# Rescheduled loads and visits of the down-projection weight quantisation in the FFN phase, with schedule tracing

A Trainium2 kernel in raw Bass for eight cores, reviewed for correctness before it was run.

## The reference

~~~python
import numpy as np
import jax
import jax.numpy as jnp
def _softmax(x, axis=-1):
    return jax.nn.softmax(x, axis=axis)
def _gelu(x):
    return jax.nn.gelu(x, approximate=True)
def _silu(x):
    return jax.nn.silu(x)
def _sigmoid(x):
    return jax.nn.sigmoid(x)
def _layernorm(x, axis=-1, eps=1e-5):
    m = jnp.mean(x, axis=axis, keepdims=True)
    v = jnp.var(x, axis=axis, keepdims=True)
    return (x - m) / jnp.sqrt(v + eps)
def _scatter_add(tgt, idx, src, axis=0):
    return tgt.at[idx].add(src)
def _segment_sum(src, seg, n):
    return jax.ops.segment_sum(src, seg, n)
kernel_name = 'mk_prb_d1_jaxref_1024_896dfb'
def setup_inputs(seed: int = 0):
    np.random.seed(seed)
    _w = jnp.asarray
    def _L0_attn_setup():
        import jax, jax.numpy as jnp
        import numpy as np
        D_MODEL = 1024
        B, S = (4, 4096)
        def _linear_scan(x_scan, a):
            def combine(l, r):
                al, xl = l
                ar, xr = r
                return (al * ar, ar * xl + xr)
            _, h = jax.lax.associative_scan(combine, (a, x_scan), axis=1)
            return h
        key = jax.random.key(seed)
        ks = jax.random.split(key, 4)
        scale = 1.0 / np.sqrt(D_MODEL)
        return {'x': jax.random.normal(ks[0], (B, S, D_MODEL), dtype=jnp.float32), 'Wg': jax.random.normal(ks[1], (D_MODEL, D_MODEL), dtype=jnp.float32) * scale, 'bg': jnp.zeros((D_MODEL,), dtype=jnp.float32), 'Wv': jax.random.normal(ks[2], (D_MODEL, D_MODEL), dtype=jnp.float32) * scale, 'bv': jnp.zeros((D_MODEL,), dtype=jnp.float32), 'Wd': jax.random.normal(ks[3], (D_MODEL, D_MODEL), dtype=jnp.float32) * scale, 'bd': jnp.ones((D_MODEL,), dtype=jnp.float32)}
    _L0_attn_in = _L0_attn_setup()
    def _L0_ffn_setup():
        import jax, jax.numpy as jnp
        import numpy as np
        HIDDEN = 1024
        INNER = 4096
        def _weight_quant(w):
            scale = 1.0 / jnp.clip(jnp.mean(jnp.abs(w)), 1e-05)
            wq = jnp.clip(jnp.round(w * scale), -1.0, 1.0) / scale
            return w + jax.lax.stop_gradient(wq - w)
        def _act_quant(x):
            scale = 127.0 / jnp.clip(jnp.max(jnp.abs(x), axis=-1, keepdims=True), 1e-05)
            xq = jnp.clip(jnp.round(x * scale), -128.0, 127.0) / scale
            return x + jax.lax.stop_gradient(xq - x)
        def _bitlinear(x, w):
            return jnp.einsum('bsi,oi->bso', _act_quant(x), _weight_quant(w))
        key = jax.random.key(seed)
        k0, k1, k2, k3 = jax.random.split(key, 4)
        x = jax.random.normal(k0, (4, 2048, HIDDEN), dtype=jnp.float32)
        w_gate = jax.random.normal(k1, (INNER, HIDDEN), dtype=jnp.float32) / np.sqrt(HIDDEN)
        w_up = jax.random.normal(k2, (INNER, HIDDEN), dtype=jnp.float32) / np.sqrt(HIDDEN)
        w_down = jax.random.normal(k3, (HIDDEN, INNER), dtype=jnp.float32) / np.sqrt(INNER)
        return {'x': x, 'w_gate': w_gate, 'w_up': w_up, 'w_down': w_down}
    _L0_ffn_in = _L0_ffn_setup()
    _d = {
        "L0_attn_x": _L0_attn_in["x"],
        "L0_attn_Wg": _L0_attn_in["Wg"],
        "L0_attn_bg": _L0_attn_in["bg"],
        "L0_attn_Wv": _L0_attn_in["Wv"],
        "L0_attn_bv": _L0_attn_in["bv"],
        "L0_attn_Wd": _L0_attn_in["Wd"],
        "L0_attn_bd": _L0_attn_in["bd"],
        "L0_ffn_w_gate": _L0_ffn_in["w_gate"],
        "L0_ffn_w_up": _L0_ffn_in["w_up"],
        "L0_ffn_w_down": _L0_ffn_in["w_down"],
    }
    _x0 = _d["L0_attn_x"]
    _d["L0_attn_x"] = jax.random.normal(jax.random.fold_in(jax.random.key(seed), 1), (8, 4096, 1024), dtype=_x0.dtype)
    del _x0
    return _d
def reference(L0_attn_x, L0_attn_Wg, L0_attn_bg, L0_attn_Wv, L0_attn_bv, L0_attn_Wd, L0_attn_bd, L0_ffn_w_gate, L0_ffn_w_up, L0_ffn_w_down):
    def _L0_attn_ref(x, Wg, bg, Wv, bv, Wd, bd):
        import jax, jax.numpy as jnp
        import numpy as np
        D_MODEL = 1024
        B, S = (4, 4096)
        def _linear_scan(x_scan, a):
            def combine(l, r):
                al, xl = l
                ar, xr = r
                return (al * ar, ar * xl + xr)
            _, h = jax.lax.associative_scan(combine, (a, x_scan), axis=1)
            return h
        g = jnp.einsum('bsd,de->bse', x, Wg) + bg
        v = jnp.einsum('bsd,de->bse', x, Wv) + bv
        d = jnp.einsum('bsd,de->bse', x, Wd) + bd
        x_scan = jax.nn.sigmoid(g) * jnp.tanh(v)
        a = 0.001 + 0.998 * jax.nn.sigmoid(d)
        return _linear_scan(x_scan, a)
    def _L0_ffn_ref(x, w_gate, w_up, w_down):
        import jax, jax.numpy as jnp
        import numpy as np
        HIDDEN = 1024
        INNER = 4096
        def _weight_quant(w):
            scale = 1.0 / jnp.clip(jnp.mean(jnp.abs(w)), 1e-05)
            wq = jnp.clip(jnp.round(w * scale), -1.0, 1.0) / scale
            return w + jax.lax.stop_gradient(wq - w)
        def _act_quant(x):
            scale = 127.0 / jnp.clip(jnp.max(jnp.abs(x), axis=-1, keepdims=True), 1e-05)
            xq = jnp.clip(jnp.round(x * scale), -128.0, 127.0) / scale
            return x + jax.lax.stop_gradient(xq - x)
        def _bitlinear(x, w):
            return jnp.einsum('bsi,oi->bso', _act_quant(x), _weight_quant(w))
        gate = jax.nn.silu(_bitlinear(x, w_gate))
        up = _bitlinear(x, w_up)
        return _bitlinear(gate * up, w_down)
    x = L0_attn_x
    xn = _layernorm(x, axis=-1)
    x = x + _L0_attn_ref(xn, L0_attn_Wg, L0_attn_bg, L0_attn_Wv, L0_attn_bv, L0_attn_Wd, L0_attn_bd) + _L0_ffn_ref(xn, L0_ffn_w_gate, L0_ffn_w_up, L0_ffn_w_down)
    return x
~~~

## The kernel before

This version passed the check below.

~~~python
import numpy as np
import concourse.bass as bass
import concourse.mybir as mybir
from concourse.bass_utils import run_bass_kernel_spmd
from contextlib import ExitStack
F32 = mybir.dt.float32
BF16 = mybir.dt.bfloat16
FP8 = mybir.dt.float8e4
I32 = mybir.dt.int32
I16 = mybir.dt.int16
AF = mybir.ActivationFunctionType
OP = mybir.AluOpType
AX = mybir.AxisListType
MAGIC = 12582912.0
RSQRT_SEED = 1597463007.0
T_TOK = 4096
D = 1024
INNER = 4096
TB = 512
NB = T_TOK // TB
NT = T_TOK // 128
EPS = 1e-5
SB0 = 16512
A0 = SB0
B0 = A0 + 32768
C0 = B0 + 32768
D0 = C0 + 32768
E0 = D0 + 65536
class Sem:
    def __init__(self, name):
        self.name = name
        self.h = None
        self.n = 0
class Line:
    def __init__(self, sem):
        self.sem = sem
        self.code = []
        self.passed = {}
    def need(self, toks):
        for tok in toks:
            if tok is None:
                continue
            sem, val = tok
            if self.passed.get(sem.name, 0) < val:
                self.passed[sem.name] = val
                self.code.append(lambda e, _s=sem, _v=val: e.wait_ge(_s.h, _v))
    def do(self, build, *toks):
        self.need(toks)
        sem = self.sem
        sem.n += 1
        self.code.append(lambda e, _b=build, _s=sem: _b(e).then_inc(_s.h, 1))
        return (sem, sem.n)
    def plain(self, build, *toks):
        self.need(toks)
        self.code.append(lambda e, _b=build: _b(e))
    def dma(self, sem, build, *toks):
        self.need(toks)
        sem.n += 16
        self.code.append(lambda e, _b=build, _s=sem: _b(e).then_inc(_s.h, 16))
        return (sem, sem.n)
    def run(self, e):
        for f in self.code:
            f(e)
def build_program():
    nc = bass.Bass("TRN2", target_bir_lowering=False)
    d_x = nc.dram_tensor("x", [T_TOK, D], F32, kind="ExternalInput").ap()
    d_xT = nc.dram_tensor("xT", [NB, 8, 128, TB], F32, kind="ExternalInput").ap()
    d_wa = nc.dram_tensor("wattn", [24, 2, 128, 512], F32, kind="ExternalInput").ap()
    d_w = [nc.dram_tensor(n, [16, 4, 128, 512], F32, kind="ExternalInput").ap() for n in ("wgate", "wup", "wdown")]
    d_bias = nc.dram_tensor("biasT", [128, 24], F32, kind="ExternalInput").ap()
    d_cst = nc.dram_tensor("consts", [128, 4], F32, kind="ExternalInput").ap()
    d_ident = nc.dram_tensor("ident", [128, 128], F32, kind="ExternalInput").ap()
    d_ones = nc.dram_tensor("ones", [128, 128], F32, kind="ExternalInput").ap()
    d_out = nc.dram_tensor("out", [NB, 8, 128, TB], F32, kind="ExternalOutput").ap()
    d_dp = nc.dram_tensor("scr_dp", [NB, 4, 128], F32, kind="Internal").ap()
    d_hT = nc.dram_tensor("scr_hT", [NB, 8, 128, TB], F32, kind="Internal").ap()
    es = ExitStack()
    def at(name, shape, dt, off):
        return nc.alloc_sbuf_tensor_at(name, shape, dt, offset=off)
    with es:
        Wq = [at("Wgq", [128, 16384 * 2], FP8, A0), at("Wuq", [128, 16384 * 2], FP8, B0),
              at("Wdq", [128, 16384 * 2], FP8, C0)]
        wa_stage = [at(f"wast{j}", [128, 1024], F32, C0 + j * 4096) for j in range(8)]
        Wa = at("Wa", [128, 24 * 1024], BF16, D0)
        xnT = [at(f"xnT{j}", [128, 8, TB], BF16, D0 + 49152 + j * 8192) for j in range(2)]
        qT = [at(f"qT{j}", [128, 32, TB], BF16, D0 + j * 32768) for j in range(2)]
        o = E0
        xs_off = [o, o + 4096]
        o += 8192
        tr = [at(f"tr{j}", [128, 1024], BF16, o + j * 2048) for j in range(3)]
        o += 6144
        xqT_off = o
        xqT = [at(f"xqT{j}", [128, 8, 128], BF16, o + j * 2048) for j in range(2)]
        o += 4096
        hx = [at(f"hx{j}", [128, TB], F32, o + j * 2048) for j in range(4)]
        xt = hx[2:4]
        hx_off = o
        o += 8192
        bc_off = o
        bc = at("bc", [128, TB], F32, o)
        o += 2048
        H_off = o
        H = at("H", [128, INNER], F32, o)
        o += 16384
        xin = [at("xin0", [128, D], F32, xs_off[0]), at("xin1", [128, D], F32, xs_off[1]),
               at("xin2", [128, D], F32, H_off + 8192), at("xin3", [128, D], F32, H_off + 12288)]
        sg = [at("sg0", [128, TB], F32, H_off), at("sg1", [128, TB], F32, H_off + 2048)]
        th = [at("th0", [128, TB], F32, H_off + 4096), at("th1", [128, TB], F32, xqT_off + 2048)]
        sd = [at("sd0", [128, TB], F32, H_off + 6144), at("sd1", [128, TB], F32, bc_off)]
        slot_at = [C0 + j * 8192 for j in range(4)] + [B0 + j * 8192 for j in range(4)]
        slot_at += [D0 + 32768 + j * 8192 for j in range(4)]
        slot32 = [at(f"slot{j}", [128, 2048], F32, a) for j, a in enumerate(slot_at)]
        low16 = [t[:].bitcast(I16).rearrange("p (n two) -> p n two", two=2)[:, :, 0] for t in slot32]
        junk = [at("junk0", [128, 2048], FP8, xqT_off), at("junk1", [128, 2048], FP8, bc_off)]
        sm = {"o": o}
        def small(name, cols, dt=F32):
            t = at(name, [128, cols], dt, sm["o"])
            sm["o"] += -(-cols * 4 // 32) * 32
            return t
        ones = small("ones_sb", 128)
        ident = at("ident_sb", [128, 128], BF16, sm["o"])
        sm["o"] += 256
        ident32 = at("ident32", [128, 128], F32, H_off)
        dps = small("dps", NT)
        bias = small("bias", 24)
        cst = small("cst", 4)
        carry = small("carry", 8)
        mv = at("mv", [128, NT, 2], F32, sm["o"])
        sm["o"] += NT * 8
        rstd = small("rstd", NT)
        bn = at("bn", [128, 4, 12], F32, sm["o"])
        sm["o"] += 192
        ve = small("ve", 4)
        n1 = small("n1", 4)
        n2 = small("n2", 4)
        acc = small("acc", 48)
        wsc = small("wsc", 24)
        dx = small("dx", 4)
        q_s = small("q_s", 16)
        dpall = small("dpall", NT)
        assert sm["o"] <= 229344, sm["o"]
        pb = [nc.alloc_psum_tensor(f"pb{j}", [128, 512], F32) for j in range(8)]
        sems = {}
        def sem(name):
            s = Sem(name)
            s.h = es.enter_context(nc.semaphore(name))
            sems[name] = s
            return s
        G = sem("G")
        pe, dve, act = Line(sem("PE_s")), Line(sem("DVE_s")), Line(sem("ACT_s"))
        sp, pool = Line(None), Line(sem("POOL_s"))
        XL = [sem(f"XL{j}") for j in range(4)]
        WL = [sem(f"WL{j}") for j in range(8)]
        UL = [sem(f"UL{j}") for j in range(12)]
        TR = [sem(f"TR{j}") for j in range(3)]
        HS = [sem(f"HS{j}") for j in range(4)]
        HL = [sem(f"HL{j}") for j in range(2)]
        XT = [sem(f"XT{j}") for j in range(2)]
        OS = [sem(f"OS{j}") for j in range(2)]
        DP, BC = sem("DP"), sem("BC")
        C_MAGIC = cst[:, 0:1]
        C_NMAGIC1 = cst[:, 1:2]
        for dst, src in ((ident32, d_ident), (cst, d_cst), (bias, d_bias), (ones, d_ones)):
            act.dma(G, lambda e, o=dst, i=src: e.dma_start(out=o[:], in_=i))
        consts_in = (G, G.n)
        ident_in = dve.do(lambda e: e.tensor_copy(ident[:], ident32[:]), consts_in)
        bank_free = [None] * 8
        ring = {"n": 0, "free": [None, None, None]}
        pending = []
        def flush():
            while pending:
                pending.pop(0)()
        def turn(fill, out_ap, done, *out_free):
            j = ring["n"] % 3
            ring["n"] += 1
            full = fill(tr[j], ring["free"][j])
            def transpose():
                tok = sp.dma(TR[j], lambda e, o=out_ap, i=tr[j]: e.dma_start_transpose(o, i[:]),
                             full, *out_free)
                ring["free"][j] = tok
                done(tok)
            pending.append(transpose)
        x_free = [None] * 4
        x_full = {}
        xnT_full = {}
        xnT_free = {}
        def load_x(i, j):
            x_full[i] = sp.dma(XL[j], lambda e, o=xin[j], i_=d_x[i * 128:(i + 1) * 128, :]:
                               e.dma_start(out=o[:], in_=i_), x_free[j])
        bn_done = {}
        def stats(i, j):
            t = i % 4
            a = dve.do(lambda e, o=bn[:, t, 0:6], i_=xin[j][:, 0:512]: e.bn_stats(o, i_), x_full[i])
            b = dve.do(lambda e, o=bn[:, t, 6:12], i_=xin[j][:, 512:1024]: e.bn_stats(o, i_))
            bn_done[i] = dve.do(lambda e, o=mv[:, i, :], i_=bn[:, t, :]: e.bn_aggr(o, i_), a, b)
        rstd_done = {}
        def newton(b):
            var4 = mv[:, 4 * b:4 * b + 4, 1]
            y = rstd[:, 4 * b:4 * b + 4]
            yi = y.bitcast(I32)
            t = dve.do(lambda e: e.tensor_scalar(ve[:], var4, EPS, None, OP.add), bn_done[4 * b + 3])
            t = dve.do(lambda e: e.tensor_scalar(n1[:].bitcast(I32), ve[:].bitcast(I32), 1, None, OP.logical_shift_right), t)
            t = dve.do(lambda e: e.tensor_scalar(yi, n1[:].bitcast(I32), -1.0, RSQRT_SEED, OP.mult, OP.add), t)
            for _ in range(3):
                t = dve.do(lambda e: e.tensor_tensor(n1[:], y, y, OP.mult), t)
                t = dve.do(lambda e: e.scalar_tensor_tensor(n2[:], n1[:], -0.5, ve[:], OP.mult, OP.mult), t)
                t = dve.do(lambda e: e.scalar_tensor_tensor(y, n2[:], 1.5, y, OP.add, OP.mult), t)
            rstd_done[b] = t
        def norm(i, j):
            b, t = divmod(i, 4)
            def fill(tile, free):
                tok = dve.do(lambda e, o=tile, i_=xin[j], m=mv[:, i, 0:1], r=rstd[:, i:i + 1]:
                             e.tensor_scalar(o[:], i_[:], m, r, OP.subtract, OP.mult),
                             rstd_done[b], free)
                x_free[j] = tok
                return tok
            turn(fill, xnT[b % 2][:, :, t * 128:(t + 1) * 128], xnT_full.setdefault(b, []).append, xnT_free.get(b - 2))
        held = {}
        def norm_held(i, j):
            k = ring["n"] % 3
            ring["n"] += 1
            x_free[j] = dve.do(lambda e, o=tr[k], i_=xin[j], m=mv[:, i, 0:1], r=rstd[:, i:i + 1]:
                               e.tensor_scalar(o[:], i_[:], m, r, OP.subtract, OP.mult),
                               rstd_done[i // 4], ring["free"][k])
            held[i] = (k, x_free[j])
        def turn_half(i, hh, bank, line):
            b, t = divmod(i, 4)
            k, full = held[i]
            pe.need([full, ident_in, bank_free[bank]])
            for c in range(4):
                def mm(e, o=pb[bank][:, c * 128:(c + 1) * 128], l=tr[k][:, (4 * hh + c) * 128:(4 * hh + c + 1) * 128]):
                    return e.matmul(o, l, ident[:], start=True, stop=True)
                if c < 3:
                    pe.plain(mm)
            tok = pe.do(mm)
            if hh == 1:
                ring["free"][k] = tok
            dst = xnT[b % 2][:, 4 * hh:4 * hh + 4, t * 128:(t + 1) * 128]
            src = pb[bank][:].rearrange("p (c n) -> p c n", c=4)
            if line is act:
                tok = act.do(lambda e: e.activation(dst, src, AF.Copy, bias=0.0, scale=1.0), tok, xnT_free.get(b - 2))
            else:
                tok = dve.do(lambda e: e.tensor_copy(dst, src), tok, xnT_free.get(b - 2))
            bank_free[bank] = tok
            xnT_full.setdefault(b, []).append(tok)
        wa_full = {}
        wa_free = {}
        wa_cast = {}
        def load_wa(t):
            wa_full[t] = sp.dma(WL[t % 8], lambda e, o=wa_stage[t % 8], i_=d_wa[t]:
                                e.dma_start(out=o[:].rearrange("p (a c) -> p a c", a=2),
                                            in_=i_.rearrange("a p c -> p a c")), wa_free[t - 8] if t >= 8 else None)
        def cast_wa(t):
            m, mat = divmod(t, 3)
            dst, src = Wa[:, t * 1024:(t + 1) * 1024], wa_stage[t % 8]
            if mat == 0 or (mat == 2 and m % 2):
                tok = act.do(lambda e: e.activation(dst, src[:], AF.Copy, bias=0.0, scale=1.0), wa_full[t])
            else:
                tok = dve.do(lambda e: e.tensor_copy(dst, src[:]), wa_full[t])
            wa_free[t] = tok
            wa_cast[t] = tok
        plan = []
        def put(mat, second, u, slot, load=True, keep=False):
            plan.append((mat, second, u, slot, load, keep))
        for u in range(16):
            put(0, 0, u, (u + 4) % 8, keep=u >= 11)
        for u in range(4, 8):
            put(1, 0, u, (4, 5, 6, 4)[u - 4])
        for k in range(5):
            put(0, 1, 11 + k, (15 + k) % 8, load=False)
            put(1, 0, 8 + k, (5, 6, 7, 4, 5)[k])
        for k in range(3):
            put(0, 1, k, k)
            put(1, 0, 13 + k, (6, 7, 4)[k])
        put(0, 1, 3, 3)
        put(0, 1, 4, 0)
        put(1, 0, 2, 2, keep=True)
        put(0, 1, 5, 1)
        for u in (3, 0, 1):
            put(1, 0, u, u, keep=True)
        for k in range(5):
            put(0, 1, 6 + k, (5, 6, 7, 4, 5)[k])
        for u in (2, 3, 0, 1):
            put(1, 1, u, u, load=False)
        for u in range(4, 16):
            put(1, 1, u, (6, 7, 2, 3, 0, 1, 7, 2, 3, 0, 1, 2)[u - 4])
        for k, u in enumerate(range(6, 16)):
            put(2, 0, u, (0, 1, 2, 3, 8, 9, 10, 11, 0, 1)[k])
        for u in range(6):
            put(2, 0, u, (2, 3, 8, 9, 10, 11)[u], keep=True)
        for u in range(6):
            put(2, 1, u, (2, 3, 8, 9, 10, 11)[u], load=False)
        for u in range(6, 16):
            put(2, 1, u, u - 4 if u < 8 else 8 + u % 4)
        n_p1 = [max(v for v, p in enumerate(plan) if p[0] == mat and not p[1]) + 1 for mat in range(3)]
        v_full = {}
        v_done = {}
        slot_free = {}
        sc_done = {}
        wq_done = {0: {}, 1: {}, 2: {}}
        abs_done = {}
        junk_done = [None, None]
        nv = {"load": 0, "done": 0}
        def load_visit(v):
            mat, _, u, slot, _, _ = plan[v]
            v_full[slot] = sp.dma(UL[slot], lambda e: e.dma_start(
                out=slot32[slot][:].rearrange("p (a c) -> p a c", a=4), in_=d_w[mat][u].rearrange("a p c -> p a c")),
                                    *slot_free.get(slot, ()))
        def loads(last, most):
            n = 0
            while nv["load"] < min(last, len(plan)) and n < most:
                v = nv["load"]
                if plan[v][4]:
                    if any(plan[w][3] == plan[v][3] for w in range(min(nv["done"], v), v)):
                        return
                    load_visit(v)
                    n += 1
                nv["load"] += 1
        def visit(v):
            mat, second, u, slot, load, keep = plan[v]
            buf = slot32[slot]
            full = [v_full[slot]] + ([] if load else slot_free[slot])
            c = 8 * mat
            if not second:
                col = acc[:, mat * 16 + u:mat * 16 + u + 1]
                if keep:
                    out = junk[mat // 2][:]
                    tok = act.do(lambda e: e.activation(out, buf[:], AF.Abs, bias=0.0, scale=1.0, accum_out=col,
                                                        saturate=False),
                                 *full, last_scan["t"] if mat == 2 else None, junk_done[mat // 2])
                    junk_done[mat // 2] = tok
                else:
                    tok = act.do(lambda e: e.activation(buf[:], buf[:], AF.Abs, bias=0.0, scale=1.0, accum_out=col),
                                 *full)
                slot_free[slot] = [tok]
                abs_done[mat] = tok
                return
            dst = Wq[mat][:, u * 2048:(u + 1) * 2048]
            over = slot_free[u // 4 + (0 if mat == 2 else 4)] if mat else ()
            s = wsc[:, c:c + 1]
            if mat < 2 and u % (2 if mat == 0 else 4) == 0:
                tok = dve.do(lambda e: e.tensor_scalar(buf[:], buf[:], s, MAGIC, OP.mult, OP.add), *full, sc_done[mat])
            else:
                tok = act.do(lambda e: e.activation(buf[:], buf[:], AF.Identity, bias=C_MAGIC, scale=s),
                             *full, sc_done[mat])
            tok = dve.do(lambda e: e.tensor_scalar(dst, low16[slot], 1.0, -1.0, OP.min, OP.max, saturate=False),
                         tok, *over)
            slot_free[slot] = [tok]
            wq_done[mat][u] = tok
        def visits_to(n):
            while nv["done"] < n:
                mat, second = plan[nv["done"]][:2]
                if second and mat not in sc_done:
                    return
                loads(nv["done"] + 1, 9)
                visit(nv["done"])
                nv["done"] += 1
        last_scan = {"t": None}
        def mean_sum(mat):
            return dve.do(lambda e, o=wsc[:, 8 * mat + 5:8 * mat + 6], i=acc[:, mat * 16:mat * 16 + 16]:
                          e.tensor_reduce(o, i, AX.X, OP.add), abs_done[mat])
        def mean_bcast(mat, tok):
            return pe.do(lambda e, r=wsc[:, 8 * mat + 5:8 * mat + 6]:
                         e.matmul(pb[7][:, 0:1], ones[:], r, start=True, stop=True), tok, bank_free[7])
        def mean_scales(mat, tok):
            c = 8 * mat
            col = [wsc[:, c + k:c + k + 1] for k in range(6)]
            t = dve.do(lambda e: e.tensor_scalar(col[4], pb[7][:, 0:1], 1.0 / (D * INNER), EPS, OP.mult, OP.max), tok)
            bank_free[7] = t
            t = dve.do(lambda e: e.reciprocal(col[0], col[4]), t)
            t = dve.do(lambda e: e.reciprocal(col[1], col[0]), t)
            t = dve.do(lambda e: e.tensor_scalar(col[2], col[1], 0.5, None, OP.mult), t)
            sc_done[mat] = dve.do(lambda e: e.tensor_scalar(col[3], col[1], -0.5, None, OP.mult), t)
        xq_full = {}
        xq_scale = {}
        xqT_free = {}
        def ffn_x1(i):
            x = xin[i % 2]
            t = dve.do(lambda e, m=mv[:, i, 0:1], r=rstd[:, i:i + 1]:
                       e.tensor_scalar(x[:], x[:], m, r, OP.subtract, OP.mult), x_full[i])
            t = dve.do(lambda e: e.tensor_reduce(q_s[:, 0:1], x[:], AX.X, OP.max, apply_absolute_value=True), t)
            xq_max[i] = dve.do(lambda e: e.tensor_scalar(q_s[:, 1:2], q_s[:, 0:1], EPS, 1.0 / 127.0, OP.max, OP.mult), t)
            ts = dve.do(lambda e: e.reciprocal(q_s[:, 2:3], q_s[:, 1:2]), xq_max[i])
            xq_round[i] = act.do(lambda e: e.activation(x[:], x[:], AF.Identity, bias=C_MAGIC, scale=q_s[:, 2:3]), ts)
        def ffn_dx(i):
            j = 2 * (i % 2)
            dve.do(lambda e, o=dx[:, j:j + 1], w=wsc[:, 1:2]: e.tensor_scalar(o, q_s[:, 1:2], w, None, OP.mult),
                   xq_max[i], sc_done[0], silu_done.get(i - 2))
            xq_scale[i] = dve.do(lambda e, o=dx[:, j + 1:j + 2], w=wsc[:, 9:10]:
                                 e.tensor_scalar(o, q_s[:, 1:2], w, None, OP.mult), sc_done[1])
        xq_max = {}
        xq_round = {}
        silu_done = {}
        def ffn_x2(i):
            j = i % 2
            def fill(tile, free):
                tok = dve.do(lambda e, o=tile: e.tensor_scalar(o[:], xin[j][:], -MAGIC, None, OP.add),
                             xq_round[i], free)
                x_free[j] = tok
                return tok
            free = junk_done[0] if i == 0 else last_scan["t"] if i == 1 else xqT_free[i - 2]
            turn(fill, xqT[j][:], lambda tok: xq_full.update({i: tok}), free)
        load_x_order = [(0, j) for j in range(4)]
        for i, j in load_x_order:
            load_x(j, j)
        n_wa = {"n": 0}
        def load_wa_to(n):
            while n_wa["n"] < min(n, 24):
                load_wa(n_wa["n"])
                n_wa["n"] += 1
        load_wa_to(8)
        act.need([consts_in])
        pe.need([consts_in])
        t0 = dve.do(lambda e: e.memset(carry[:], 0.0))
        carry_tok = [t0] * 8
        for j in range(4):
            stats(j, j)
        newton(0)
        for j in range(4):
            norm_held(j, j)
            turn_half(j, 0, 2 * j, act)
            if j > 0:
                turn_half(j - 1, 1, 2 * j - 1, dve)
        turn_half(3, 1, 7, dve)
        for t in range(6):
            cast_wa(t)
        h_free = [None] * 4
        h_stored = {}
        scan_done = {}
        step_rel = {}
        mean_tok = {}
        to_store = []
        def store_h():
            while to_store:
                b, m, hj, tok = to_store.pop()
                h_free[hj] = h_stored[(b, m)] = pool.dma(
                    HS[hj], lambda e: e.dma_start(out=d_hT[b, m], in_=hx[hj][:]), tok)
        for b in range(NB):
            for m in range(8):
                s = 8 * b + m
                bk = [(3 * s + mat) % 7 for mat in range(3)]
                if b == 0:
                    load_wa_to(8 + 3 * (m + 2))
                if s == 6:
                    for j in range(4):
                        slot_free[j] = [wa_free[16 + 2 * j], wa_free[17 + 2 * j]]
                if s >= 5:
                    loads(68, 2)
                flush()
                if b == 0 and m == 1:
                    for j in range(4):
                        load_x(4 + j, j)
                toks = []
                for mat in range(3):
                    t = 3 * m + mat
                    bank = pb[bk[mat]]
                    pe.need([bank_free[bk[mat]]])
                    if m == 0 and mat == 0:
                        assert len(xnT_full[b]) == (8 if b < 2 else 6)
                        pe.need(xnT_full[b])
                    if b == 0:
                        pe.need([wa_cast[t]])
                    for k in range(8):
                        def mm(e, l=Wa[:, t * 1024 + k * 128:t * 1024 + (k + 1) * 128],
                               r=xnT[b % 2][:, k, :], o=bank[:], k=k):
                            return e.matmul(o, l, r, start=(k == 0), stop=(k == 7))
                        if k < 7:
                            pe.plain(mm)
                        else:
                            toks.append(pe.do(mm))
                    if b == 0 and m > 3 and mat != 1:
                        turn_half(4 + m - 4, mat // 2, 7, act)
                if 0 < b < NB - 1 and 2 < m < 7:
                    turn_half(4 * (b + 1) + 2 + (m - 3) // 2, (m - 3) % 2, 7, act)
                if m == 7:
                    xnT_free[b] = toks[2]
                p = s % 2
                fr = scan_done.get(s - 2)
                a1 = act.do(lambda e, o=sg[p], i=pb[bk[0]], c=bias[:, m:m + 1]:
                            e.activation(o[:], i[:], AF.Sigmoid, bias=c, scale=1.0), toks[0], fr)
                a2 = act.do(lambda e, o=th[p], i=pb[bk[1]], c=bias[:, 8 + m:9 + m]:
                            e.activation(o[:], i[:], AF.Tanh, bias=c, scale=1.0), toks[1])
                a3 = act.do(lambda e, o=sd[p], i=pb[bk[2]], c=bias[:, 16 + m:17 + m]:
                            e.activation(o[:], i[:], AF.Sigmoid, bias=c, scale=1.0), toks[2])
                bank_free[bk[0]], bank_free[bk[1]], bank_free[bk[2]] = a1, a2, a3
                a4 = pool.do(lambda e, o=sd[p]: e.tensor_scalar(o[:], o[:], 0.998, 0.001, OP.mult, OP.add), a3)
                store_h()
                hj = s % 4
                d1 = dve.do(lambda e, o=sg[p], i=th[p]: e.tensor_tensor(o[:], o[:], i[:], OP.mult), a2)
                d2 = dve.do(lambda e, o=hx[hj], a=sd[p], i=sg[p], c=carry[:, m:m + 1]:
                            e.tensor_tensor_scan(o[:], a[:], i[:], c, OP.mult, OP.add),
                            a4, d1, h_free[hj], carry_tok[m])
                scan_done[s] = d2
                carry_tok[m] = dve.do(lambda e, o=carry[:, m:m + 1], i=hx[hj][:, TB - 1:TB]:
                                      e.tensor_copy(o, i), d2)
                to_store.append((b, m, hj, carry_tok[m]))
                if b == 0 and m < 6:
                    for t in range(3 * (m + 2), 3 * (m + 3)):
                        cast_wa(t)
                norms = [((0, 1), (2,), (3,))[m - 3] if m in (3, 4, 5) else (), (m,) if m < 4 else ()][b > 0]
                new = [(2 * m - 12, 2 * m - 11) if m in (6, 7) else (), (m - 4,) if m > 3 else ()][b > 0]
                if b == 0 and m in (2, 3):
                    for j in (2 * m - 4, 2 * m - 3):
                        stats(4 + j, j)
                if b == 0 and m == 3:
                    newton(1)
                for j in norms:
                    if b + 1 < NB:
                        (norm_held if b == 0 or j > 1 else norm)(4 * (b + 1) + j, j)
                    if b + 2 < NB or (b + 2 == NB and j < 2):
                        pending.append(lambda i=(4 * (b + 2) if b + 2 < NB else 0) + j, j=j: load_x(i, j))
                if b + 2 < NB:
                    for j in new:
                        stats(4 * (b + 2) + j, j)
                    if m == 7:
                        newton(b + 2)
                for mat in (0, 1):
                    if mat not in mean_tok and nv["done"] >= n_p1[mat]:
                        mean_tok[mat] = [s, mean_sum(mat)]
                    if mat in mean_tok and mat not in sc_done and s == mean_tok[mat][0] + 3:
                        mean_scales(mat, mean_bcast(mat, mean_tok[mat][1]))
                visits_to(max(0, s - 6) if s < 23 else (17, 18, 20)[s - 23] if s < 26 else
                          20 + (s - 25) * 28 // 21 if s < 47 else min(64, 2 + s))
                if s == 57:
                    ffn_x1(0)
                if s == 58:
                    ffn_x2(0)
                if s == 61:
                    ffn_dx(0)
        visits_to(64)
        store_h()
        flush()
        last_scan["t"] = carry_tok[7]
        attn_done = (pe.sem, pe.sem.n)
        q_done = {}
        stt_done = {}
        qT_full = {}
        down_done = {}
        bc_tok = {"full": None, "free": None}
        dp_done = {}
        def group(i, s, mat, bank):
            pe.need([bank_free[bank]])
            if s == 0:
                pe.need([xq_full[i]])
            if i == 0:
                pe.need([wq_done[mat][2 * s], wq_done[mat][2 * s + 1]])
            for k in range(8):
                def mm(e, l=xqT[i % 2][:, k, :], r=Wq[mat][:, (s * 8 + k) * 512:(s * 8 + k + 1) * 512],
                       o=pb[bank][:], k=k):
                    return e.matmul(o, l, r, start=(k == 0), stop=(k == 7))
                if k < 7:
                    pe.plain(mm)
            return pe.do(mm)
        def silu(i, s, bank, tok):
            free = q_done[(i - 1, s // 2, 1)] if i > 0 else last_scan["t"]
            c = dx[:, 2 * (i % 2):2 * (i % 2) + 1]
            bank_free[bank] = silu_done[(i, s)] = act.do(
                lambda e, o=H[:, s * 512:(s + 1) * 512], p=pb[bank]:
                e.activation(o, p[:], AF.Silu, bias=0.0, scale=c), tok, free, xq_scale[i])
            silu_done[i] = silu_done[(i, s)]
        def hidden(i, s, bank, tok):
            c = dx[:, 2 * (i % 2) + 1:2 * (i % 2) + 2]
            bank_free[bank] = stt_done[(i, s)] = dve.do(
                lambda e, o=H[:, s * 512:(s + 1) * 512], p=pb[bank]:
                e.scalar_tensor_tensor(o, p[:], c, o, OP.mult, OP.mult), silu_done[(i, s)], tok, xq_scale[i])
            if s == 4:
                dve.do(lambda e: e.tensor_reduce(q_s[:, 4:5], H[:, 0:2048], AX.X, OP.max,
                                                 apply_absolute_value=True), stt_done[(i, 3)])
            if s == 6:
                dve.do(lambda e: e.tensor_reduce(q_s[:, 5:6], H[:, 2048:3072], AX.X, OP.max,
                                                 apply_absolute_value=True), stt_done[(i, 5)])
        def quant_scales(i):
            dp = dpall[:, i:i + 1]
            t = dve.do(lambda e: e.tensor_reduce(q_s[:, 6:7], H[:, 3072:4096], AX.X, OP.max,
                                                 apply_absolute_value=True), stt_done[(i, 7)])
            t = dve.do(lambda e: e.tensor_reduce(q_s[:, 7:8], q_s[:, 4:7], AX.X, OP.max), t)
            dp_done[i] = dve.do(lambda e: e.tensor_scalar(dp, q_s[:, 7:8], EPS, 1.0 / 127.0, OP.max, OP.mult), t)
            return dve.do(lambda e: e.reciprocal(q_s[:, 8:9], dp), dp_done[i])
        def quant_round(i, pc, tok):
            hp = H[:, pc * 1024:(pc + 1) * 1024]
            q_done[(i, pc, 0)] = act.do(lambda e: e.activation(hp, hp, AF.Identity, bias=C_MAGIC, scale=q_s[:, 8:9]),
                                        tok)
        def quant_turn(i, pc):
            b, t = divmod(i, 4)
            hp = H[:, pc * 1024:(pc + 1) * 1024]
            def fill(tile, free):
                q_done[(i, pc, 1)] = dve.do(lambda e, o=tile: e.tensor_scalar(o[:], hp, -MAGIC, None, OP.add),
                                            q_done[(i, pc, 0)], free)
                return q_done[(i, pc, 1)]
            free = [down_done[(b - 2, 7)]] if b >= 2 else [attn_done] if b == 0 else slot_free[8 + pc]
            turn(fill, qT[b % 2][:, pc * 8:(pc + 1) * 8, t * 128:(t + 1) * 128], qT_full.setdefault(b, []).append, *free)
            flush()
        def quant(i, s):
            for pc in ((0, 1), (2,), (3,))[s]:
                quant_round(i, pc, qtok["t"] if pc == 0 else None)
            for pc in ((0, 1), (2,), (3,))[s]:
                quant_turn(i, pc)
        qtok = {"t": None}
        def down_scale(b):
            cols = slice(4 * b, 4 * b + 4)
            t = dve.do(lambda e, w=wsc[:, 17:18]: e.tensor_scalar(dps[:, cols], dpall[:, cols], w, None, OP.mult),
                       dp_done[4 * b + 3], sc_done[2])
            dp_stored[b] = pool.dma(DP, lambda e: e.dma_start(out=d_dp[b].rearrange("t p -> p t"), in_=dps[:, cols],
                                                              allow_slow_non_contiguous=True), t)
        def down_scale_in(b):
            row = d_dp[b].rearrange("(o t) p -> o (t p)", o=1).to_broadcast([128, TB])
            bc_tok["full"] = pool.dma(BC, lambda e: e.dma_start(out=bc[:], in_=row),
                                      dp_stored[b], bc_tok["free"], last_scan["t"], junk_done[1])
        dp_stored = {}
        hx_full = {}
        hx_free = [h_stored[(7, 4)], h_stored[(7, 5)]]
        xt_free = [h_stored[(7, 6)], h_stored[(7, 7)]]
        def load_hx(g):
            b, m = divmod(g, 8)
            j = g % 2
            t1 = pool.dma(HL[j], lambda e: e.dma_start(out=hx[j][:], in_=d_hT[b, m]), hx_free[j], h_stored[(b, m)])
            t2 = pool.dma(XT[j], lambda e: e.dma_start(out=xt[j][:], in_=d_xT[b, m]), xt_free[j])
            hx_full[g] = (t1, t2)
        def down(g, bank):
            b, m = divmod(g, 8)
            j = g % 2
            pe.need([bank_free[bank]])
            if m == 0:
                pe.need(qT_full[b])
            if g < 8:
                pe.need([wq_done[2][2 * m], wq_done[2][2 * m + 1]])
            for c in range(32):
                def mm(e, l=Wq[2][:, (m * 32 + c) * 128:(m * 32 + c + 1) * 128], r=qT[b % 2][:, c, :],
                       o=pb[bank][:], c=c):
                    return e.matmul(o, l, r, start=(c == 0), stop=(c == 31))
                if c < 31:
                    pe.plain(mm)
                else:
                    down_done[(b, m)] = pe.do(mm)
            a = dve.do(lambda e: e.tensor_tensor(hx[j][:], hx[j][:], xt[j][:], OP.add), *hx_full[g])
            t = dve.do(lambda e: e.tensor_tensor(xt[j][:], pb[bank][:], bc[:], OP.mult),
                       down_done[(b, m)], bc_tok["full"], a)
            bank_free[bank] = t
            bc_tok["free"] = t
            t = dve.do(lambda e: e.tensor_tensor(hx[j][:], hx[j][:], xt[j][:], OP.add), t)
            xt_free[j] = t
            hx_free[j] = pool.dma(OS[j], lambda e: e.dma_start(out=d_out[b, m], in_=hx[j][:]), t)
            if g + 2 < 64:
                load_hx(g + 2)
        place = {}
        for g in range(64):
            b, m = divmod(g, 8)
            if b == 0:
                place[5 * 8 + 5 + 3 * m] = g
            elif b < 6:
                place[4 * (b + 1) * 8 + 7 + 4 * m] = g
            elif b == 6 and m < 5:
                place[28 * 8 + 7 + 4 * m] = g
        bkn = {"n": 0}
        def next_bank():
            bkn["n"] += 1
            return bkn["n"] % 6
        for j in range(8, 12):
            slot_free[j] = [attn_done]
        load_hx(0)
        load_hx(1)
        for i in range(NT):
            if i + 2 < NT:
                load_x(i + 2, i % 2)
            for s in range(8):
                sl = 8 * i + s
                if sl < 40:
                    loads(len(plan), 1)
                pg, pu = next_bank(), next_bank()
                g_tok = group(i, s, 0, pg)
                u_tok = group(i, s, 1, pu)
                if s < 3 and i > 0:
                    quant(i - 1, s)
                silu(i, s, pg, g_tok)
                hidden(i, s, pu, u_tok)
                if s == 7:
                    xqT_free[i] = u_tok
                    qtok["t"] = quant_scales(i)
                if i < NT - 1 and s == (2 if i else 0):
                    ffn_x1(i + 1)
                    ffn_dx(i + 1)
                if i < NT - 1 and s == (3 if i else 1):
                    ffn_x2(i + 1)
                    flush()
                if sl < 40:
                    visits_to(64 + max(0, sl) * 16 // 18 if sl < 19 else 80 + max(0, sl - 23))
                if sl == 20:
                    mw = mean_sum(2)
                if sl == 23:
                    mean_scales(2, mean_bcast(2, mw))
                if i == 4 and s == 7:
                    down_scale(0)
                    down_scale_in(0)
                if i >= 8 and i % 4 == 0 and s == 0:
                    down_scale(i // 4 - 1)
                if i >= 8 and i % 4 == 0 and s == 4:
                    down_scale_in(i // 4 - 1)
                if sl in place:
                    down(place[sl], 6)
        i = NT - 1
        down_scale(NB - 1)
        quant_round(i, 0, qtok["t"])
        for pc in range(1, 4):
            quant_round(i, pc, None)
        for pc in range(4):
            quant_turn(i, pc)
        down(53, 6)
        down(54, 0)
        down(55, 1)
        down_scale_in(NB - 1)
        for m in range(8):
            down(56 + m, (2, 3, 4, 5, 6, 0, 1, 2)[m])
        for j in range(2):
            pool.need([(OS[j], OS[j].n)])
        block = es.enter_context(nc.Block())
        @block.sync
        def _(e):
            sp.run(e)
        @block.gpsimd
        def _(e):
            pool.run(e)
        @block.vector
        def _(e):
            dve.run(e)
        @block.scalar
        def _(e):
            act.run(e)
        @block.tensor
        def _(e):
            pe.run(e)
    return nc
_NC_CACHE = {}
def kernel(L0_attn_x, L0_attn_Wg, L0_attn_bg, L0_attn_Wv, L0_attn_bv,
           L0_attn_Wd, L0_attn_bd, L0_ffn_w_gate, L0_ffn_w_up, L0_ffn_w_down):
    f = np.float32
    x = np.ascontiguousarray(np.asarray(L0_attn_x, dtype=f))
    B = x.shape[0]
    wa = np.stack([np.asarray(w, f).reshape(8, 128, 8, 128) for w in (L0_attn_Wg, L0_attn_Wv, L0_attn_Wd)])
    wa = np.ascontiguousarray(wa.transpose(3, 0, 2, 1, 4)).reshape(24, 128, 2, 512)
    wa = np.ascontiguousarray(wa.transpose(0, 2, 1, 3))
    bias = np.concatenate([np.asarray(v, f).reshape(8, 128).T for v in (L0_attn_bg, L0_attn_bv, L0_attn_bd)], axis=1)
    def gate_up(w):
        w = np.asarray(w, f).reshape(8, 512, 2, 4, 128)
        return np.ascontiguousarray(w.transpose(0, 2, 3, 4, 1)).reshape(16, 4, 128, 512)
    wd = np.asarray(L0_ffn_w_down, f).reshape(8, 128, 2, 4, 4, 128)
    wd = np.ascontiguousarray(wd.transpose(0, 2, 3, 5, 4, 1)).reshape(16, 4, 128, 512)
    cst = np.zeros((128, 4), f)
    cst[:, 0] = MAGIC
    cst[:, 1] = -(MAGIC - 1.0)
    common = dict(wattn=wa, wgate=gate_up(L0_ffn_w_gate), wup=gate_up(L0_ffn_w_up), wdown=wd,
                  biasT=np.ascontiguousarray(bias), consts=cst, ident=np.eye(128, dtype=f), ones=np.ones((128, 128), f))
    if "nc" not in _NC_CACHE:
        _NC_CACHE["nc"] = build_program()
    nc = _NC_CACHE["nc"]
    in_maps = []
    for b in range(B):
        xT = np.ascontiguousarray(x[b].reshape(NB, TB, 8, 128).transpose(0, 2, 3, 1))
        in_maps.append(dict(x=np.ascontiguousarray(x[b]), xT=xT, **common))
    res = run_bass_kernel_spmd(nc, in_maps, core_ids=list(range(B)))
    outs = [np.asarray(r["out"], f).transpose(0, 3, 1, 2).reshape(T_TOK, D) for r in res.results]
    return np.stack(outs, axis=0)
~~~

## The change

The change spreads the second pass over `w_down` more thinly across the FFN slabs, so that its ScalarE and VectorE work competes less with the silu, hidden and quantise steps. The last four visits run at one per two slabs, up to slab 43. From slab 8 on, weight prefetch moves from one load per slab to two per slab in the slabs with `s > 2`, issued after the visits, away from the slabs that carry the `quant` transposes. Print lines show the resulting order of steps, loads and visits while the program is built.

~~~diff
--- before.py
+++ after.py
@@ -301,8 +301,9 @@
         abs_done = {}
         junk_done = [None, None]
         nv = {"load": 0, "done": 0}
         def load_visit(v):
+            print("   L",v,plan[v])
             mat, _, u, slot, _, _ = plan[v]
             v_full[slot] = sp.dma(UL[slot], lambda e: e.dma_start(
                 out=slot32[slot][:].rearrange("p (a c) -> p a c", a=4), in_=d_w[mat][u].rearrange("a p c -> p a c")),
                                     *slot_free.get(slot, ()))
@@ -316,8 +317,9 @@
                     load_visit(v)
                     n += 1
                 nv["load"] += 1
         def visit(v):
+            print("V",v,plan[v])
             mat, second, u, slot, load, keep = plan[v]
             buf = slot32[slot]
             full = [v_full[slot]] + ([] if load else slot_free[slot])
             c = 8 * mat
@@ -437,8 +439,9 @@
                     HS[hj], lambda e: e.dma_start(out=d_hT[b, m], in_=hx[hj][:]), tok)
         for b in range(NB):
             for m in range(8):
                 s = 8 * b + m
+                print("STEP",s)
                 bk = [(3 * s + mat) % 7 for mat in range(3)]
                 if b == 0:
                     load_wa_to(8 + 3 * (m + 2))
                 if s == 6:
@@ -663,9 +666,10 @@
             if i + 2 < NT:
                 load_x(i + 2, i % 2)
             for s in range(8):
                 sl = 8 * i + s
-                if sl < 40:
+                print("SLAB",sl)
+                if sl < 8:
                     loads(len(plan), 1)
                 pg, pu = next_bank(), next_bank()
                 g_tok = group(i, s, 0, pg)
                 u_tok = group(i, s, 1, pu)
@@ -681,10 +685,13 @@
                     ffn_dx(i + 1)
                 if i < NT - 1 and s == (3 if i else 1):
                     ffn_x2(i + 1)
                     flush()
-                if sl < 40:
-                    visits_to(64 + max(0, sl) * 16 // 18 if sl < 19 else 80 + max(0, sl - 23))
+                if sl < 44:
+                    visits_to(64 + sl * 16 // 18 if sl < 19 else 80 + min(max(0, sl - 23), 12) if sl < 36 else
+                              92 + (sl - 35) // 2)
+                if 8 <= sl < 44 and s > 2:
+                    loads(len(plan), 2)
                 if sl == 20:
                     mw = mean_sum(2)
                 if sl == 23:
                     mean_scales(2, mean_bcast(2, mw))
~~~

## The check

The check is the build for the chip, then a run in the instruction-level simulator with its race detector on. The run must end, and the outputs must be finite and agree with the reference within bounds. The ways it can end:

A. it passes
B. a data race: two accesses to the same memory (SBUF, PSUM or DRAM) that nothing orders, a PSUM bank conflict among them
C. a semaphore race: a wait that different increments can meet, or an increment or clear that is not ordered with a wait and can change what the wait sees
D. deadlock or hang: instructions wait on each other for ever, whether the build finds the cycle, the simulator stops, or the run times out
E. NaN or inf turns up in an output or on the way
F. wrong values: finite, but they differ from the reference by more than the check allows
G. a read of memory that was never written or still holds another tile's data, or an access out of bounds
H. the build refuses the kernel: no space, an operand or instruction that the hardware rules do not allow, or a check of the builder such as low-precision accumulation
I. the chip stops the program with an error

## The review, before the run

**Plan indices.** `plan` has 96 entries. Entries 64–79 are the `w_down` abs pass, 80–85 quantise u=0..5 from kept slots, and 86–95 quantise u=6..15 after a reload. The last four entries, 92–95 (u=12..15), use slots 8, 9, 10 and 11 by `8 + u % 4`.

**What shares those slots.** `slot_at` puts slots 8–11 at `D0 + 32768 + j * 8192`, which is exactly `qT[1]`. Piece `pc` of `qT[1]` is 8 × 512 bf16 = 8192 bytes, so it lies on slot `8 + pc`. The only guard is in `quant_turn`: `free = ... else slot_free[8 + pc]` for b = 1. That list is read while the program is built, so it covers only visits already traced.

**First use of `qT[1]`.** Tile i=4 (b=1, t=0) is quantised during i=5. `quant(i - 1, s)` does pieces 0 and 1 at sl=40, piece 2 at sl=41 and piece 3 at sl=42. Within a slab this call stands before `visits_to`.

**Old schedule.** `80 + max(0, sl-23)` reaches 96 at sl=39. Every slot was released one slab before sl=40.

**New schedule.** The count is 92 at sl=35 and 36, 93 at 37 and 38, 94 at 39 and 40, 95 at 41 and 42, and 96 at 43.
- Visit 92 (slot 8) is at sl=37 and visit 93 (slot 9) at sl=39. Both precede sl=40, so pieces 0 and 1 are safe.
- Visit 94 (slot 10) is at sl=41, after `quant(4, 1)` in that slab. Piece 2 therefore sees `slot_free[10]` from visit 90.
- Visit 95 (slot 11) is at sl=43, but piece 3 is turned at sl=42 with the token of visit 91.

**Loads into those slots.** The gate `8 <= sl < 44 and s > 2` issues 92 and 93 at sl=35, then 94 and 95 at sl=36. Visits 90 and 91 are done by then, so the check inside `loads` lets them go. The new weights are therefore sent to slots 10 and 11 before the transposes.

**Consequence.** The transpose into `qT[1][:, 16:24, 0:128]` waits only for its `tr` fill and visit 90. It does not wait for `UL[10]` of load 94. Both DMAs are on the SP queue, but the Trainium skill's DMA page says that queue order does not order their writes.

Visit 94 then runs an in-place ScalarE `AF.Identity` over all of slot 10, followed by a VectorE read of `low16[10]`. Its waits are `v_full[10]` and `sc_done[2]`, never the transpose's `TR` token. So a DMA write and ScalarE's read and write of the same bytes are unordered. Slot 11 repeats the pattern.

On a chip, u=14 and u=15 could be quantised from overwritten data. MAGIC-sized words could also land in the activations of tile 4, so values could be far off as well.

**Checked and found safe.**
- Deadlock: each wait uses a token already emitted on its line, so trace order is a valid execution order. Moving loads on SP keeps that.
- On-demand loads: `visits_to` still calls `loads(nv["done"] + 1, 9)`, so no visit lacks its data.
- `Wq[2]` destinations over slots 0–3: plan order is unchanged, and `over` still names the last user (visits 72, 73, 86 and 87).
- Abs pass: it ends at sl=18, before `mean_sum(2)` at sl=20. `sc_done[2]` exists at sl=23, before visit 80 at sl=24.
- `junk[1]` over `bc`: it is last written by visit 79, and `down_scale_in(0)` at sl=39 waits for it.
- `down(0)` at sl=45: all `wq_done[2]` keys exist by sl=43.
- Semaphore counts: each slot keeps its own `UL`, and the increments are unchanged.
- PSUM banks, shapes and dtypes are untouched. The prints only run at build time.

**Least trust:** `92 + (sl - 35) // 2` against `slot_free[8 + pc]` at sl=41 and sl=42.

Chances: A 4%, B 85%, C 1%, D 2%, E 1%, F 5%, G 1%, H 1%, I 0%.
Forecast: B.

## The result

The version failed with a data race.

~~~text
RaceCondition: Single-core race (core 0)
WRITE(qT1_58) without proper synchronization with prior op WRITE(slot10_90) that updates UL10 to 64, but this WRITE only waited on UL10 >= 48. Both are SDMA packets (numbered per (queue, engine) ring, over the whole run, in the order their producers registered them): prior is packets on HWDGE queue of SP (qSPDynamicHW) engines 0,1,2,3,4,5,6,7,8,9,10,11,12,13,14,15 (#176 on engine 0); current is packets on HWDGE queue of SP (qSPDynamicHW) engines 0,1,2,3,4,5,6,7,8,9,10,11,12,13,14,15 (#181 on engine 0): the two DMAs spray these bytes over their engines differently (or the simulator does not kno [cut]
Prior Instruction I-424 :  SP DMACopy out=[dt.float32@slot10_90_set:[[2048, 128], [512, 4], [1, 512]]] in=[dt.float32@wdown_set+3670016:[[512, 128], [65536, 4], [1, 512]]] queue=qSPDynamicHW mode=Copy oob_is_err=True cce_op=AluOpType.bypass single_packet=False ant_dge_precooked=True  update:S[UL10]+=16
Current Instruction I-433 :  SP DmaTransposeAnt out=[dt.bfloat16@qT1_58_set+8192:[[16384, 128], [512, 8], [1, 128]]] in=[dt.bfloat16@tr2_61_set:[[1024, 128], [1, 1024]]] tile_src_rows=16 tile_src_cols=128  update:S[TR2]+=16
~~~

## The repair

A later version passed the same check. Against the failing version:

~~~diff
--- before.py
+++ after.py
@@ -686,14 +686,14 @@
                 if i < NT - 1 and s == (3 if i else 1):
                     ffn_x2(i + 1)
                     flush()
-                if sl < 44:
-                    visits_to(64 + sl * 16 // 18 if sl < 19 else 80 + min(max(0, sl - 23), 12) if sl < 36 else
-                              92 + (sl - 35) // 2)
-                if 8 <= sl < 44 and s > 2:
+                if sl < 39:
+                    visits_to(64 + min(sl * 16 // 17, 16) if sl < 20 else
+                              80 + min(max(0, sl - 20), 15 if sl < 38 else 16))
+                if 8 <= sl < 39 and s > 2:
                     loads(len(plan), 2)
+                if sl == 18:
+                    mw = mean_sum(2)
                 if sl == 20:
-                    mw = mean_sum(2)
-                if sl == 23:
                     mean_scales(2, mean_bcast(2, mw))
                 if i == 4 and s == 7:
                     down_scale(0)
~~~

## Why

**The lines.** The fault is the tail of the new visit schedule, `92 + (sl - 35) // 2`, set against the guard in `quant_turn`, `slot_free[8 + pc]`. That guard is read while the program is built. It names whatever visit was last traced on the slot, not the last visit the slot will ever have.

**The shared bytes.** Slots 8–11 and `qT[1]` both start at `D0 + 32768`. Slot 10 is piece 2 of `qT[1]`, rows 16 to 23 of its 32.

**Reading the message.**
- The source offset 3670016 is 14 × 262144, so the prior write loads u=14 of `w_down`. That is plan entry 94, on slot 10.
- The destination offset 8192 is 16 × 512, which is piece 2, columns 0–127. That is tile i=4, the first tile of block 1.
- Slot 10 is loaded four times, for u=12, 4, 10 and 14, which bring `UL[10]` to 16, 32, 48 and 64. "updates UL10 to 64" is therefore load 94. "only waited on UL10 >= 48" is what visit 90 (u=10) had waited for.

**Order of events.**
1. Visit 90 is traced at sl=34, where the schedule reaches 91. The next prefetches, at sl=35 and sl=36, issue loads 92 to 95. Load 94 goes into slot 10 at sl=36.
2. At sl=41, `quant(4, 1)` stands before `visits_to`. The count is still 94, so visit 94 has not been traced and `slot_free[10]` is still visit 90's token.
3. The transpose waits for its `tr` fill and for visit 90, both counts of the VectorE semaphore. Neither depends on load 94.
4. Visit 94, whose wait for `UL[10]` at 64 could have been passed on, comes later in the same slab.

Load and transpose are both on SP's queue. The tool does not accept queue order as ordering these two writes; the part of its message that is not cut off says that "the two DMAs spray these bytes over their engines differently (or the simulator does not kno".

**The old version.** It reached 96 at sl=39, one slab before the first piece is turned at sl=40. All four guards then named visits 92 to 95.

**The repair.** What cures it is the count `80 + min(max(0, sl - 20), 15 if sl < 38 else 16)`, now under `if sl < 39:`. The count is 95 at sl=35 and 96 at sl=38. Visit 94 is traced at sl=35 and visit 95 at sl=38, so the guards at sl=41 and 42 name the final users. Each of those visits waited for its load, so the transposes are ordered behind load, ScalarE pass and VectorE read. This is a real ordering; no check is silenced.

The other lines support the pace. The abs pass now ends at sl=17, `mean_sum(2)` moves to sl=18 and `mean_scales` to sl=20, so quantising starts at sl=21 at one visit per slab. With `mean_scales` left at sl=23, the visits would by the code only wait and then catch up at sl=24 (not run). The load window `8 <= sl < 39` only follows the shorter schedule. The prints are untouched and play no part.

**Not settled.** The run stopped at its first report. The same gap on slot 11 (visit 95 at sl=43, piece 3 at sl=42), and the clash of visit 94's in-place pass with the transpose, follow from the code but are not shown. The repaired guard still depends on build order: a later schedule that traces a slot's last visit in or after the slab that first turns its piece (sl=40 for slots 8 and 9, 41 for slot 10, 42 for slot 11) would open the gap again.

## On a chip

It would probably do harm. The Trainium skill's page "DMA: Bandwidth & Descriptors" says that two DMAs through the same engine and queue are not ordered in their writes; and by the code, ScalarE's in-place pass of visit 94 can run after the transpose has landed, which spoils both u=14 of `w_down` and the activations of tile 4. No run on a chip is shown, and the load may well have landed long before the transpose, so the clash with the visit is the likelier damage.

## The review in hindsight

The review was right. The deciding step was to notice that `slot_free[8 + pc]` is read at build time and so "covers only visits already traced", and then to count both sides by slab: piece 2 at sl=41 and piece 3 at sl=42, against visits 94 and 95 at sl=41 and 43. It also placed `quant` before `visits_to` within the slab; without that, sl=41 would have looked safe.

It found the pair the tool reports, load 94 on slot 10 against the transpose of piece 2, and said why the shared SP queue does not order them. Its conclusion put more weight on the second pair, the transpose against ScalarE's pass, which the run did not report. That does not change the letter.

## What to carry to other kernels

When a builder keeps "last user" tokens in a table that is read during tracing, a guard covers only what was traced before it. After any change of schedule, recount for each shared buffer the trip in which its last old use is traced and the trip in which its first new use is traced, including the order of calls inside one trip. Two DMAs into the same bytes are ordered by a wait on the first one's completion semaphore, or on something that itself waited for it; being on one queue is not enough.
